# A change to a kernel

A Trainium2 kernel in Tile. Each change is traced through the code before it is run; then its result is given, and at the end why.

## The reference

~~~python
import numpy as np
import jax
import jax.numpy as jnp
def _softmax(x, axis=-1):
    return jax.nn.softmax(x, axis=axis)
def _gelu(x):
    return jax.nn.gelu(x, approximate=True)
def _silu(x):
    return jax.nn.silu(x)
def _sigmoid(x):
    return jax.nn.sigmoid(x)
def _layernorm(x, axis=-1, eps=1e-5):
    m = jnp.mean(x, axis=axis, keepdims=True)
    v = jnp.var(x, axis=axis, keepdims=True)
    return (x - m) / jnp.sqrt(v + eps)
def _scatter_add(tgt, idx, src, axis=0):
    return tgt.at[idx].add(src)
def _segment_sum(src, seg, n):
    return jax.ops.segment_sum(src, seg, n)
kernel_name = 'mk_adj_preln_d2_adj_512_87f22c'
def setup_inputs(seed: int = 0):
    np.random.seed(seed)
    _w = jnp.asarray
    def _rec_inputs():
        import jax
        import jax.numpy as jnp
        _gk = jax.random.key(seed)
        x = -0.0002928 + 1 * jax.random.normal(jax.random.fold_in(_gk, 1), (64, 256, 512), jnp.float32)
        _w = (1.0 + jnp.arange(256, dtype=jnp.float32)) ** -0.5
        _w = _w / _w.mean()
        _pij = jnp.clip(0.015625 * _w[:, None] * _w[None, :], 0.0, 1.0)
        _a = jax.random.uniform(jax.random.fold_in(_gk, 2), (64, 256, 256)) < _pij
        adj = _a
        return x, adj
    x, adj = _rec_inputs()
    def _L0_gnn_setup():
        import jax, jax.numpy as jnp
        import numpy as np
        QUERY_DIM = 512
        HEADS = 4
        DIM_HEAD = 64
        INNER = HEADS * DIM_HEAD
        B, N = (4, 2048)
        key = jax.random.key(seed)
        ks = jax.random.split(key, 6)
        s = 1.0 / np.sqrt(QUERY_DIM)
        x = jax.random.normal(ks[0], (B, N, QUERY_DIM), dtype=jnp.float32)
        adjacency_mask = jax.random.randint(ks[1], (B, N, N), 0, 2) > 0
        Wq = jax.random.normal(ks[2], (QUERY_DIM, INNER), dtype=jnp.float32) * s
        Wk = jax.random.normal(ks[3], (QUERY_DIM, INNER), dtype=jnp.float32) * s
        Wv = jax.random.normal(ks[4], (QUERY_DIM, INNER), dtype=jnp.float32) * s
        Wo = jax.random.normal(ks[5], (INNER, QUERY_DIM), dtype=jnp.float32) * (1.0 / np.sqrt(INNER))
        bo = jnp.zeros((QUERY_DIM,), dtype=jnp.float32)
        return {'x': x, 'adjacency_mask': adjacency_mask, 'Wq': Wq, 'Wk': Wk, 'Wv': Wv, 'Wo': Wo, 'bo': bo}
    _L0_gnn_all = _L0_gnn_setup()
    _L0_gnn_in = {k: v for k, v in _L0_gnn_all.items() if k in ('Wq', 'Wk', 'Wv', 'Wo', 'bo', )}
    del _L0_gnn_all
    def _L1_gnn_setup():
        import jax, jax.numpy as jnp
        import numpy as np
        EMB = 512
        HEADS = 8
        HEAD_DIM = 64
        INNER = HEADS * HEAD_DIM
        B, S = (2, 2048)
        SCALE = HEAD_DIM ** (-0.5)
        MIN_SCORE = -1000000000.0
        LN_EPS = 1e-05
        key = jax.random.key(seed)
        ks = jax.random.split(key, 6)
        x = jax.random.normal(ks[0], (B, S, EMB), dtype=jnp.float32)
        graph_mask = jax.random.uniform(ks[1], (B, S, S)) < 0.05
        gamma = jnp.ones((EMB,), jnp.float32)
        beta = jnp.zeros((EMB,), jnp.float32)
        w_qkv = jax.random.normal(ks[2], (3 * INNER, EMB), jnp.float32) * EMB ** (-0.5)
        w_out = jax.random.normal(ks[3], (EMB, INNER), jnp.float32) * INNER ** (-0.5)
        b_out = jnp.zeros((EMB,), jnp.float32)
        return {'x': x, 'graph_mask': graph_mask, 'gamma': gamma, 'beta': beta, 'w_qkv': w_qkv, 'w_out': w_out, 'b_out': b_out}
    _L1_gnn_all = _L1_gnn_setup()
    _L1_gnn_in = {k: v for k, v in _L1_gnn_all.items() if k in ('gamma', 'beta', 'w_qkv', 'w_out', 'b_out', )}
    del _L1_gnn_all
    return {
        "x": x,
        "adj": adj,
        "L0_gnn_Wq": _L0_gnn_in["Wq"],
        "L0_gnn_Wk": _L0_gnn_in["Wk"],
        "L0_gnn_Wv": _L0_gnn_in["Wv"],
        "L0_gnn_Wo": _L0_gnn_in["Wo"],
        "L0_gnn_bo": _L0_gnn_in["bo"],
        "L1_gnn_gamma": _L1_gnn_in["gamma"],
        "L1_gnn_beta": _L1_gnn_in["beta"],
        "L1_gnn_w_qkv": _L1_gnn_in["w_qkv"],
        "L1_gnn_w_out": _L1_gnn_in["w_out"],
        "L1_gnn_b_out": _L1_gnn_in["b_out"],
    }
def reference(x, adj, L0_gnn_Wq, L0_gnn_Wk, L0_gnn_Wv, L0_gnn_Wo, L0_gnn_bo, L1_gnn_gamma, L1_gnn_beta, L1_gnn_w_qkv, L1_gnn_w_out, L1_gnn_b_out):
    import jax
    import jax.numpy as jnp
    def _L0_gnn_ref(x, adjacency_mask, Wq, Wk, Wv, Wo, bo):
        import jax, jax.numpy as jnp
        import numpy as np
        QUERY_DIM = 512
        HEADS = 4
        DIM_HEAD = 64
        INNER = HEADS * DIM_HEAD
        B, N = (4, 2048)
        scale = DIM_HEAD ** (-0.5)
        def split_heads(t):
            b, n, _ = t.shape
            return t.reshape(b, n, HEADS, DIM_HEAD).transpose(0, 2, 1, 3)
        q = split_heads(x @ Wq)
        k = split_heads(x @ Wk)
        v = split_heads(x @ Wv)
        sim = jnp.einsum('bhid,bhjd->bhij', q, k) * scale
        neg = -jnp.finfo(sim.dtype).max
        sim = jnp.where(adjacency_mask[:, None, :, :], sim, neg)
        attn = jax.nn.softmax(sim, axis=-1)
        out = jnp.einsum('bhij,bhjd->bhid', attn, v)
        out = out.transpose(0, 2, 1, 3).reshape(x.shape[0], x.shape[1], INNER)
        return out @ Wo + bo
    def _L1_gnn_ref(x, graph_mask, gamma, beta, w_qkv, w_out, b_out):
        import jax, jax.numpy as jnp
        import numpy as np
        EMB = 512
        HEADS = 8
        HEAD_DIM = 64
        INNER = HEADS * HEAD_DIM
        B, S = (2, 2048)
        SCALE = HEAD_DIM ** (-0.5)
        MIN_SCORE = -1000000000.0
        LN_EPS = 1e-05
        bsz, seq_len, _ = x.shape
        mu = jnp.mean(x, axis=-1, keepdims=True)
        var = jnp.mean(jnp.square(x - mu), axis=-1, keepdims=True)
        h = (x - mu) * jax.lax.rsqrt(var + LN_EPS) * gamma + beta
        qkv = h @ w_qkv.T
        q, k, v = jnp.split(qkv, 3, axis=-1)
        q = q.reshape(bsz, seq_len, HEADS, HEAD_DIM)
        k = k.reshape(bsz, seq_len, HEADS, HEAD_DIM)
        v = v.reshape(bsz, seq_len, HEADS, HEAD_DIM)
        scores = jnp.einsum('bihd,bjhd->bhij', q, k) * SCALE
        eye = jnp.eye(seq_len, dtype=bool)[None]
        mask = graph_mask | eye
        scores = jnp.where(mask[:, None], scores, MIN_SCORE)
        probs = jax.nn.softmax(scores, axis=-1)
        out = jnp.einsum('bhij,bjhd->bihd', probs, v)
        out = out.reshape(bsz, seq_len, INNER)
        return out @ w_out.T + b_out
    h = jnp.maximum(_layernorm(x, axis=-1), 0.0)
    x = x + _L0_gnn_ref(h, adj, L0_gnn_Wq, L0_gnn_Wk, L0_gnn_Wv, L0_gnn_Wo, L0_gnn_bo)
    h = jnp.maximum(_layernorm(x, axis=-1), 0.0)
    x = x + _L1_gnn_ref(h, adj, L1_gnn_gamma, L1_gnn_beta, L1_gnn_w_qkv, L1_gnn_w_out, L1_gnn_b_out)
    return x
~~~

## The kernel

This version passes the check below.

~~~python
from contextlib import ExitStack
import concourse.bass as bass
import concourse.tile as tile
from concourse import mybir
from concourse.masks import make_identity
from concourse._compat import with_exitstack
FP = mybir.dt.float32
BF = mybir.dt.bfloat16
U8 = mybir.dt.uint8
I32 = mybir.dt.int32
AF = mybir.ActivationFunctionType
ALU = mybir.AluOpType
EPS = 1e-5
BIG = 1e30
SMAX = 3e38
LIMIT = 1e20
@with_exitstack
def general_path(
    ctx: ExitStack,
    tc: tile.TileContext,
    x: bass.AP,
    adj: bass.AP,
    wq: bass.AP,
    wk: bass.AP,
    wv: bass.AP,
    wo: bass.AP,
    bo: bass.AP,
    gamma: bass.AP,
    beta: bass.AP,
    w_qkv: bass.AP,
    w_out: bass.AP,
    b_out: bass.AP,
    out: bass.AP,
):
    nc = tc.nc
    P = 128
    B, N, D = x.shape
    DH = 64
    G = 2
    NIC = N // P
    NT = G * NIC
    T = G * N
    NC = D // P
    I0 = wq.shape[1]
    I1 = w_out.shape[1]
    PR0, PR1 = I0 // P, I1 // P
    SCALE = DH ** -0.5
    const = ctx.enter_context(tc.tile_pool(name="gconst", bufs=1))
    io = ctx.enter_context(tc.tile_pool(name="gio", bufs=1))
    act = ctx.enter_context(tc.tile_pool(name="gact", bufs=1))
    sm = ctx.enter_context(tc.tile_pool(name="gsm", bufs=2))
    stat = ctx.enter_context(tc.tile_pool(name="gstat", bufs=2))
    ps_sc = ctx.enter_context(tc.tile_pool(name="gps_sc", bufs=3, space=bass.MemoryType.PSUM))
    ps_pt = ctx.enter_context(tc.tile_pool(name="gps_pt", bufs=2, space=bass.MemoryType.PSUM))
    ps_mm = ctx.enter_context(tc.tile_pool(name="gps_mm", bufs=3, space=bass.MemoryType.PSUM))
    ident = const.tile([P, P], FP, name="ident")
    make_identity(nc, ident)
    offdiag = const.tile([P, NIC, N], FP, name="offdiag")
    nc.gpsimd.memset(offdiag, 1.0)
    for t in range(NIC):
        nc.gpsimd.tensor_scalar(
            offdiag[:, t, t * P:(t + 1) * P], ident, -1.0, 1.0, op0=ALU.mult, op1=ALU.add
        )
    mhalf = const.tile([P, NT], FP, name="mhalf")
    nc.gpsimd.memset(mhalf, -0.5)
    wqkv0 = const.tile([P, NC, 3, I0], FP, name="wqkv0")
    for k, w in enumerate((wq, wk, wv)):
        nc.scalar.dma_start(wqkv0[:, :, k, :], w.rearrange("(c p) o -> p c o", p=P))
    wo0 = const.tile([P, PR0, D], FP, name="wo0")
    nc.scalar.dma_start(wo0, wo.rearrange("(c p) o -> p c o", p=P))
    def row(v, name):
        t = const.tile([P, D], FP, name=name)
        nc.scalar.dma_start(t, bass.AP(tensor=v.tensor, offset=v.offset, ap=[[0, P], [1, D]]))
        return t
    bo_b = row(bo, "bo_b")
    bout_b = row(b_out, "bout_b")
    gb = const.tile([P, 2, NC], FP, name="gb")
    wqkv1 = const.tile([P, NC, 3 * I1], FP, name="wqkv1")
    wo1 = const.tile([P, PR1, D], FP, name="wo1")
    def late_weights():
        gbr = const.tile([2 * NC, P], FP, name="gbr")
        nc.scalar.dma_start(gbr[:NC], gamma.rearrange("(c p) -> c p", p=P))
        nc.scalar.dma_start(gbr[NC:], beta.rearrange("(c p) -> c p", p=P))
        pg = ps_mm.tile([P, 2, NC], FP, name="mm")
        nc.tensor.transpose(pg.rearrange("p a c -> p (a c)"), gbr, ident[:2 * NC, :2 * NC])
        nc.vector.tensor_copy(gb, pg)
        for src, dst in ((w_qkv, wqkv1), (w_out, wo1)):
            rows, nin = src.shape[0] // P, src.shape[1] // P
            for r0 in range(0, rows, 4):
                wr = act.tile([P, 4, src.shape[1]], FP, name="wr", tag=("h1", "oT1")[r0 // 4 % 2])
                nc.scalar.dma_start(wr, src[r0 * P:(r0 + 4) * P].rearrange("(r p) i -> p r i", p=P))
                for c in range(nin):
                    pw = ps_mm.tile([P, 4 * P], FP, name="mm")
                    for r in range(4):
                        nc.tensor.transpose(
                            pw[:, r * P:(r + 1) * P], wr[:, r, c * P:(c + 1) * P], ident
                        )
                    nc.vector.tensor_copy(dst[:, c, r0 * P:(r0 + 4) * P], pw)
    def moments(src, name):
        mv = stat.tile([P, NT, 2], FP, name=name)
        for t in range(NT):
            bs = stat.tile([P, 6], FP, name="bs")
            nc.vector.bn_stats(bs, src[:, t, :])
            nc.vector.bn_aggr(mv[:, t, :], bs)
        return mv
    def rsqrt(var, name):
        r = stat.tile([P, NT], FP, name=name)
        nc.gpsimd.tensor_tensor(r, var, mhalf, ALU.pow)
        return r
    def center_scale(dst, src, mv, r):
        for t in range(NT):
            nc.vector.tensor_scalar(
                dst[:, t, :], src[:, t, :], mv[:, t, 0:1], r[:, t:t + 1],
                op0=ALU.subtract, op1=ALU.mult,
            )
    def transposed(h, name, evacuate):
        hT = act.tile([P, NC, T], FP, name=name)
        for c in range(NC):
            ph = ps_mm.tile([P, T], FP, name="mm")
            for t in range(NT):
                nc.tensor.transpose(ph[:, t * P:(t + 1) * P], h[:, t, c * P:(c + 1) * P], ident)
            evacuate(hT[:, c, :], ph, c)
        return hT
    def project(hT, w, inner, lyr):
        pairs = inner // P
        qT = act.tile([P, pairs, T], FP, name=f"qT{lyr}")
        kT = act.tile([P, pairs, T], FP, name=f"kT{lyr}")
        v = act.tile([P, NT, inner], FP, name=f"v{lyr}")
        for pr in range(pairs):
            for k, dst in ((0, qT), (1, kT)):
                pp = ps_mm.tile([P, T], FP, name="mm")
                for c in range(NC):
                    nc.tensor.matmul(
                        pp, w(c, k)[:, pr * P:(pr + 1) * P], hT[:, c, :],
                        start=(c == 0), stop=(c == NC - 1),
                    )
                nc.scalar.copy(dst[:, pr, :], pp)
        for t in range(NT):
            pv = ps_mm.tile([P, T], FP, name="mm")
            for c in range(NC):
                nc.tensor.matmul(
                    pv[:, :inner], hT[:, c, t * P:(t + 1) * P], w(c, 2),
                    start=(c == 0), stop=(c == NC - 1),
                )
            nc.scalar.copy(v[:, t, :], pv[:, :inner])
        return qT, kT, v
    def probs(qT, kT, neg, g, pr):
        sc = [ps_sc.tile([P, NIC, N], FP, name="sc") for _ in range(2)]
        for ic in range(NIC):
            for e in range(2):
                rows = slice(e * DH, (e + 1) * DH)
                i0 = g * N + ic * P
                nc.tensor.matmul(
                    sc[e][:, ic, :], qT[rows, pr, i0:i0 + P], kT[rows, pr, g * N:(g + 1) * N],
                    start=True, stop=True,
                )
        pm = sm.tile([P, 2, NIC, N], FP, name="pm")
        st = stat.tile([P, 3, 2, NIC], FP, name="st")
        for e in range(2):
            for ic in range(NIC):
                nc.vector.tensor_tensor_reduce(
                    out=pm[:, e, ic, :], in0=sc[e][:, ic, :], in1=neg[:, g * NIC + ic, :],
                    scale=-SCALE, scalar=SMAX, op0=ALU.add, op1=ALU.min,
                    accum_out=st[:, 0, e, ic:ic + 1],
                )
                nc.scalar.activation(
                    pm[:, e, ic, :], pm[:, e, ic, :], AF.Exp,
                    bias=st[:, 0, e, ic:ic + 1], scale=-1.0,
                    accum_out=st[:, 1, e, ic:ic + 1],
                )
            nc.vector.reciprocal(st[:, 2, e, :], st[:, 1, e, :])
            for ic in range(NIC):
                nc.vector.tensor_scalar(
                    pm[:, e, ic, :], pm[:, e, ic, :], st[:, 2, e, ic:ic + 1], None, op0=ALU.mult
                )
        return pm
    def weigh(pm, v, oT, g, pr):
        pT = sm.tile([P, 2, NIC, N], FP, name="pT")
        for e in range(2):
            pp = ps_pt.tile([P, NIC, N], FP, name="pt")
            for jc in range(NIC):
                for ic in range(NIC):
                    nc.tensor.transpose(
                        pp[:, jc, ic * P:(ic + 1) * P], pm[:, e, ic, jc * P:(jc + 1) * P], ident
                    )
            nc.vector.tensor_copy(pT[:, e], pp)
        po = ps_mm.tile([P, T], FP, name="mm")
        for jc in range(NIC):
            for e in range(2):
                c0 = pr * P + e * DH
                nc.tensor.matmul(
                    po[e * DH:(e + 1) * DH, :N], v[:, g * NIC + jc, c0:c0 + DH], pT[:, e, jc, :],
                    start=(jc == 0), stop=(jc == NIC - 1),
                )
        nc.scalar.copy(oT[:, pr, g * N:(g + 1) * N], po[:, :N])
    def attend(qkv, neg, pairs, lyr):
        qT, kT, v = qkv
        oT = act.tile([P, pairs, T], FP, name=f"oT{lyr}")
        units = [(g, pr) for g in range(G) for pr in range(pairs)]
        pending = []
        for u in units:
            pending.append((probs(qT, kT, neg, *u), u))
            if len(pending) > 2:
                pm, w = pending.pop(0)
                weigh(pm, v, oT, *w)
        for pm, w in pending:
            weigh(pm, v, oT, *w)
        return oT
    def combine(oT, w, pairs, res):
        for t in range(NT):
            po = ps_mm.tile([P, T], FP, name="mm")
            for pr in range(pairs):
                nc.tensor.matmul(
                    po[:, :D], oT[:, pr, t * P:(t + 1) * P], w[:, pr, :],
                    start=(pr == 0), stop=(pr == pairs - 1),
                )
            nc.vector.tensor_tensor(res[:, t, :], po[:, :D], res[:, t, :], ALU.add)
    def prepare(xt, ad):
        n0 = io.tile([P, NT, N], FP, name="n0")
        nc.gpsimd.tensor_scalar(n0, ad, -1.0, BIG, op0=ALU.add, op1=ALU.mult)
        n1 = io.tile([P, NT, N], FP, name="n1")
        for g in range(G):
            nc.gpsimd.tensor_tensor(
                n1[:, g * NIC:(g + 1) * NIC, :], n0[:, g * NIC:(g + 1) * NIC, :], offdiag, ALU.mult
            )
        mv = moments(xt, "mv0")
        ve = stat.tile([P, NT], FP, name="ve0")
        nc.vector.tensor_scalar(ve, mv[:, :, 1], EPS, None, op0=ALU.add)
        h = act.tile([P, NT, D], FP, name="h0")
        center_scale(h, xt, mv, rsqrt(ve, "r0"))
        for t in range(NT):
            nc.gpsimd.tensor_tensor(xt[:, t, :], xt[:, t, :], bo_b, ALU.add)
        hT = transposed(
            h, "hT0", lambda d, p, c: nc.scalar.activation(d, p, AF.Relu)
        )
        qkv = project(hT, lambda c, k: wqkv0[:, c, k, :], I0, 0)
        return n0, n1, qkv
    def layer1_front(x1):
        mv = moments(x1, "mv1")
        ge = act.tile([P, NT, D], FP, name="h1")
        for t in range(NT):
            nc.vector.tensor_scalar(
                ge[:, t, :], x1[:, t, :], mv[:, t, 0:1], 0.0, op0=ALU.subtract, op1=ALU.max
            )
        mg = moments(ge, "mg")
        ve = stat.tile([P, NT], FP, name="ve1")
        nc.vector.tensor_scalar(ve, mv[:, :, 1], EPS, EPS, op0=ALU.add, op1=ALU.mult)
        nc.vector.tensor_tensor(ve, ve, mg[:, :, 1], ALU.add)
        center_scale(ge, ge, mg, rsqrt(ve, "r1"))
        for t in range(NT):
            nc.gpsimd.tensor_tensor(x1[:, t, :], x1[:, t, :], bout_b, ALU.add)
        return ge
    def layer1_project(ge):
        hT = transposed(
            ge, "hT1",
            lambda d, p, c: nc.vector.tensor_scalar(
                d, p, gb[:, 0, c:c + 1], gb[:, 1, c:c + 1], op0=ALU.mult, op1=ALU.add
            ),
        )
        return project(hT, lambda c, k: wqkv1[:, c, k * I1:(k + 1) * I1], I1, 1)
    late_weights()
    with tc.For_i(0, B, G) as first:
        graphs = bass.ds(first, G)
        xt = io.tile([P, NT, D], FP, name="xt")
        nc.sync.dma_start(xt, x[graphs].rearrange("g (t p) d -> p (g t) d", p=P))
        ad = io.tile([P, NT, N], U8, name="ad")
        nc.sync.dma_start(ad, adj[graphs].rearrange("g (t p) j -> p (g t) j", p=P))
        n0, n1, qkv0 = prepare(xt, ad)
        oT0 = attend(qkv0, n0, PR0, 0)
        combine(oT0, wo0, PR0, xt)
        qkv1 = layer1_project(layer1_front(xt))
        oT1 = attend(qkv1, n1, PR1, 1)
        combine(oT1, wo1, PR1, xt)
        nc.sync.dma_start(out[graphs].rearrange("g (t p) d -> p (g t) d", p=P), xt)
@with_exitstack
def fast_path(
    ctx: ExitStack,
    tc: tile.TileContext,
    x: bass.AP,
    adj: bass.AP,
    wq: bass.AP,
    wk: bass.AP,
    wv: bass.AP,
    wo: bass.AP,
    bo: bass.AP,
    gamma: bass.AP,
    beta: bass.AP,
    w_qkv: bass.AP,
    w_out: bass.AP,
    b_out: bass.AP,
    out: bass.AP,
    ident: bass.AP,
    extremes: bass.AP,
):
    nc = tc.nc
    P = 128
    B, N, D = x.shape
    DH = 64
    G = 2
    NSTEP = B // G
    NIC = N // P
    NT = G * NIC
    T = G * N
    NC = D // P
    I0 = wq.shape[1]
    I1 = w_out.shape[1]
    PR0, PR1 = I0 // P, I1 // P
    SCALE = DH ** -0.5
    const = ctx.enter_context(tc.tile_pool(name="const", bufs=1))
    io = ctx.enter_context(tc.tile_pool(name="io", bufs=2))
    act = ctx.enter_context(tc.tile_pool(name="act", bufs=1))
    sm = ctx.enter_context(tc.tile_pool(name="sm", bufs=2))
    stat = ctx.enter_context(tc.tile_pool(name="stat", bufs=4))
    dram = ctx.enter_context(tc.tile_pool(name="dram", bufs=2, space=bass.MemoryType.DRAM))
    ps_sc = ctx.enter_context(tc.tile_pool(name="ps_sc", bufs=4, space=bass.MemoryType.PSUM))
    ps_mm = ctx.enter_context(tc.tile_pool(name="ps_mm", bufs=1, space=bass.MemoryType.PSUM))
    ctx.enter_context(tc.manual_schedule(engines={mybir.EngineType.PE, mybir.EngineType.DVE, mybir.EngineType.Activation, mybir.EngineType.Pool}))
    banks, held = ["m0", "m1", "m2", "m3"], set()
    def mm_tile(shape, dt=FP, hold=False):
        tag = next(b for b in banks if b not in held)
        banks.remove(tag)
        banks.append(tag)
        if hold:
            held.add(tag)
        return ps_mm.tile(shape, dt, name="mm", tag=tag)
    identb = const.tile([P, P], BF, name="identb")
    nc.vector.tensor_copy(identb, ident)
    offdiag = const.tile([P, G, P], BF, name="offdiag")
    for g in range(G):
        nc.vector.tensor_scalar(offdiag[:, g, :], ident, -1.0, 1.0, op0=ALU.mult, op1=ALU.add)
    ones = const.tile([P, 32], FP, name="ones")
    nc.vector.memset(ones, 1.0)
    mhalf = const.tile([P, NT], FP, name="mhalf")
    nc.gpsimd.memset(mhalf, -0.5)
    NB = 7
    A_OF = {(0, 0): 0, (0, 1): 1, (1, 0): 2, (1, 1): 3}
    B_OF = ((0, 8, 7), (1, 3, 1))
    O_OF = ((0, 6, 5), (1, 3, 1))
    PRODUCT = {1: (0, 0), 2: (1, 1), 3: (6, 2), 4: (3, 6), 5: (2, 3), 6: (4, 4), 7: (5, 5)}
    def weight_sum(eng, w, i):
        n, a, b, op = (
            (5, 0, 2, ALU.subtract), (2, 2, 3, ALU.add), (4, 2, 0, ALU.subtract), (6, 1, 4, ALU.subtract),
        )[i]
        eng.tensor_tensor(w[:, n], w[:, a], w[:, b], op)
    def act_sums0(b, eng=nc.gpsimd):
        eng.tensor_tensor(b[:, 3], b[:, 7 if b.shape[1] > NB else 5], b[:, 0], ALU.subtract)
    def act_sums1(b, eng=nc.gpsimd):
        eng.tensor_tensor(b[:, 4], b[:, 2], b[:, 3], ALU.subtract)
        eng.tensor_tensor(b[:, 5], b[:, 2], b[:, 7 if b.shape[1] > NB else 5], ALU.subtract)
        eng.tensor_tensor(b[:, 6], b[:, 1], b[:, 4], ALU.subtract)
    H0, H1, HD = I0 // 2, I1 // 2, D // 2
    HC, HP0, HP1 = NC // 2, PR0 // 2, PR1 // 2
    wqk0 = const.tile([P, NB, HC, 2, H0], FP, name="wqk0")
    wv0 = const.tile([P, NC, I0], FP, name="wv0")
    wo0 = const.tile([P, NB, HP0, HD], FP, name="wo0")
    wqkv1 = const.tile([P, NB, HC, 3, H1], FP, name="wqkv1")
    wo1 = const.tile([P, NB, HP1, HD], FP, name="wo1")
    bo_b = const.tile([P, D], FP, name="bo_b")
    bout_b = const.tile([P, D], FP, name="bout_b")
    gb = const.tile([P, 2, NC], FP, name="gb")
    def first_weights():
        for i in range(2):
            for k, w in enumerate((wq, wk)):
                nc.sync.dma_start(
                    wqk0[:, 2 * i:2 * i + 2, :, k, :].rearrange("p j c o -> p (j c) o"),
                    w[:, i * H0:(i + 1) * H0].rearrange("(c p) o -> p c o", p=P),
                )
        nc.scalar.dma_start(wv0, wv.rearrange("(c p) o -> p c o", p=P))
        for i in range(2):
            nc.scalar.dma_start(
                wo0[:, 2 * i:2 * i + 2].rearrange("p j c o -> p (j c) o"),
                wo[:, i * HD:(i + 1) * HD].rearrange("(c p) o -> p c o", p=P),
            )
        for v, t in ((bo, bo_b), (b_out, bout_b)):
            nc.scalar.dma_start(t, bass.AP(tensor=v.tensor, offset=v.offset, ap=[[0, P], [1, D]]))
        gbr = sm.tile([2 * NC, P], FP, name="gbr", tag="inv", bufs=1)
        nc.scalar.dma_start(gbr[:NC], gamma.rearrange("(c p) -> c p", p=P))
        nc.scalar.dma_start(gbr[NC:], beta.rearrange("(c p) -> c p", p=P))
        return gbr
    def gamma_beta(gbr):
        pg = mm_tile([P, 2, NC])
        nc.tensor.transpose(pg.rearrange("p a c -> p (a c)"), gbr, ident[:2 * NC, :2 * NC])
        nc.vector.tensor_copy(gb, pg)
    def weight_loads():
        pair = act.tile([P, 2, 4, D], FP, name="wr", tag="oT1")
        blocks = [
            pair[:, 0], pair[:, 1],
            act.tile([P, 4, D], FP, name="wr", tag="v1"), io.tile([P, 4, D], FP, name="wr", tag="xt"),
        ]
        for n, wr in enumerate(blocks):
            src, r0 = (w_qkv, 4 * n) if n < 3 else (w_out, 0)
            nc.scalar.dma_start(wr, src[r0 * P:(r0 + 4) * P].rearrange("(r p) i -> p r i", p=P))
        return blocks
    def weight_block(wr, n, c):
        pw = mm_tile([P, 4 * P])
        for r in range(4):
            nc.tensor.transpose(pw[:, r * P:(r + 1) * P], wr[:, r, c * P:(c + 1) * P], ident)
        for i in range(2):
            blk = A_OF[i, c // HC]
            dst = wqkv1[:, blk, c % HC, n, :] if n < 3 else wo1[:, blk, c % HC, :]
            copy = nc.vector.tensor_copy if i == 0 and c % 2 == 0 else nc.scalar.copy
            copy(dst, pw[:, i * H1:(i + 1) * H1])
    S = [dict() for _ in range(NSTEP)]
    def load_h(s):
        h = act.tile([P, NT, D], FP, name="h")
        src = x[s * G:(s + 1) * G].rearrange("g (t p) d -> p (g t) d", p=P)
        if s == 0:
            for t in range(NT):
                nc.sync.dma_start(h[:, t, :], src[:, t, :])
        else:
            nc.sync.dma_start(h, src)
        ad = io.tile([P, NT, N], U8, name="ad", bufs=1)
        nc.sync.dma_start(ad, adj[s * G:(s + 1) * G].rearrange("g (t p) j -> p (g t) j", p=P))
        S[s].update(h=h, ad=ad)
    def load_x(s):
        xt = io.tile([P, NT, D], FP, name="xt")
        nc.sync.dma_start(xt, x[s * G:(s + 1) * G].rearrange("g (t p) d -> p (g t) d", p=P))
        S[s]["xt"] = xt
    def first_bias(s):
        xt = S[s]["xt"]
        for t in range(NT):
            nc.gpsimd.tensor_tensor(xt[:, t, :], xt[:, t, :], bo_b, ALU.add)
    def adjacency_cast(s):
        S[s]["adb"] = act.tile([P, NT, N], BF, name="adb", tag="ab")
        nc.gpsimd.tensor_copy(S[s]["adb"], S[s]["ad"])
    def neighbours(s, g):
        st = S[s]
        if g == 0:
            st["any"] = stat.tile([P, NT], BF, name="any_of", bufs=2)
        rows = slice(g * NIC, (g + 1) * NIC)
        nc.vector.tensor_reduce(
            st["any"][:, rows], st["ad"][:, rows], axis=mybir.AxisListType.X, op=ALU.max
        )
    def spread_neighbours(s):
        row = dram.tile([NT, P], BF, name="row")
        nc.sync.dma_start(row.rearrange("t p -> p t"), S[s]["any"])
        ne = S[s]["ne"] = act.tile([P, T], BF, name="ne")
        nc.sync.dma_start(ne, bass.AP(tensor=row.tensor, offset=row.offset, ap=[[0, P], [1, T]]))
    def adjacency_turn(s):
        adb = S[s]["adb"]
        pa = mm_tile([P, NIC, G, N], BF)
        for g in range(G):
            for kc in range(NIC):
                for ic in range(NIC):
                    nc.tensor.transpose(
                        pa[:, kc, g, ic * P:(ic + 1) * P],
                        adb[:, g * NIC + ic, kc * P:(kc + 1) * P], identb,
                    )
        S[s]["adT"] = act.tile([P, NIC, G, N], BF, name="adT", tag="ab")
        nc.scalar.copy(S[s]["adT"], pa)
    def masks(s):
        st = S[s]
        adT = st["adT"]
        n1 = st["n1"] = act.tile([P, NIC, G, N], BF, name="n1", bufs=3)
        n0 = st["n0"] = act.tile([P, NIC, G, N], BF, name="n0")
        nc.gpsimd.tensor_scalar(n1, adT, -1.0, BIG, op0=ALU.add, op1=ALU.mult)
        for kc in range(NIC):
            nc.gpsimd.tensor_tensor(
                n0[:, kc].rearrange("p g n -> p (g n)"),
                n1[:, kc].rearrange("p g n -> p (g n)"), st["ne"], ALU.mult,
            )
        for kc in range(NIC):
            v = n1[:, kc, :, kc * P:(kc + 1) * P]
            nc.gpsimd.tensor_tensor(v, v, offdiag, ALU.mult)
    def moments(mv, src, t):
        bs = stat.tile([P, 6], FP, name="bs", bufs=2)
        nc.vector.bn_stats(bs, src[:, t, :])
        nc.vector.bn_aggr(mv[:, t, 0:2], bs)
    def row_scales(s, var):
        st = S[s]
        st["r"] = stat.tile([P, NT], FP, name="r", bufs=2)
        st["mr"] = stat.tile([P, NT], FP, name="mr", bufs=2)
        nc.gpsimd.tensor_tensor(st["r"], var, mhalf, ALU.pow)
        nc.gpsimd.tensor_scalar(
            st["mr"], st["mean"][:, :, 0], -1.0, 0.0, op0=ALU.mult, op1=ALU.add
        )
        nc.gpsimd.tensor_tensor(st["mr"], st["mr"], st["r"], ALU.mult)
    def scale_row(s, t):
        h, r, mr = S[s]["h"], S[s]["r"][:, t:t + 1], S[s]["mr"][:, t:t + 1]
        if s == 0 and t % 2:
            nc.vector.tensor_scalar(h[:, t, :], h[:, t, :], r, mr, op0=ALU.mult, op1=ALU.add)
        else:
            nc.scalar.activation(h[:, t, :], h[:, t, :], AF.Identity, bias=mr, scale=r)
    def norm0(s, t):
        st = S[s]
        if t == 0:
            st["mean"] = stat.tile([P, NT, 2], FP, name="mv0", bufs=2)
        moments(st["mean"], st["h"], t)
        if t == NT - 1:
            ve = stat.tile([P, NT], FP, name="ve", bufs=2)
            nc.gpsimd.tensor_scalar(
                ve, st["mean"][:, :, 1], EPS, 1.0, op0=ALU.add, op1=ALU.mult
            )
            row_scales(s, ve)
    NORM1 = (2, 3, 0, 1)
    def norm1(s, k):
        st, x1, t = S[s], S[s]["xt"], NORM1[k]
        if k == 0:
            st["mv"] = stat.tile([P, NT, 3], FP, name="mv1", bufs=2)
            st["mean"] = stat.tile([P, NT, 2], FP, name="mg", bufs=2)
            st["h"] = act.tile([P, NT, D], FP, name="h")
        mv, h = st["mv"], st["h"]
        moments(mv, x1, t)
        nc.scalar.mul(mv[:, t, 2:3], mv[:, t, 0:1], -1.0)
        nc.scalar.activation(h[:, t, :], x1[:, t, :], AF.Relu, bias=mv[:, t, 2:3])
    def second_bias(s, t):
        x1 = S[s]["xt"]
        nc.gpsimd.tensor_tensor(x1[:, t, :], x1[:, t, :], bout_b, ALU.add)
    def norm1_rest(s, k):
        st, t = S[s], NORM1[k]
        mv, mg, h = st["mv"], st["mean"], st["h"]
        moments(mg, h, t)
        if k == NT - 1:
            ve = stat.tile([P, NT], FP, name="ve", bufs=2)
            nc.gpsimd.tensor_scalar(ve, mv[:, :, 1], EPS, EPS, op0=ALU.add, op1=ALU.mult)
            nc.gpsimd.tensor_tensor(ve, ve, mg[:, :, 1], ALU.add)
            row_scales(s, ve)
    def transpose_h(s, lyr, c):
        st = S[s]
        if c == 0:
            st["hT"] = act.tile([P, NB + 1, HC, N], FP, name="hT")
        ph = mm_tile([P, G, N])
        pv = ph.rearrange("p g n -> p (g n)")
        for t in range(NT):
            nc.tensor.transpose(pv[:, t * P:(t + 1) * P], st["h"][:, t, c * P:(c + 1) * P], ident)
        b0, b1, step = B_OF[c // HC]
        dst = st["hT"][:, b0:b1:step, c % HC, :]
        if lyr == 0:
            nc.scalar.activation(dst, ph, AF.Relu)
        else:
            nc.scalar.activation(
                dst, ph, AF.Identity, bias=gb[:, 1, c:c + 1], scale=gb[:, 0, c:c + 1]
            )
    def evacuate(n, bank, region):
        r11, r12, r21, r22 = region
        add = nc.vector.tensor_tensor
        if n == 1:
            nc.scalar.copy(r21, bank)
        elif n == 6:
            add(r21, bank, r21, ALU.add)
        elif n == 5:
            add(r22, bank, r21, ALU.add)
        elif n == 7:
            add(r22, bank, r22, ALU.add)
        elif n == 2:
            nc.scalar.copy(r11, bank)
        elif n == 3:
            add(r12, bank, r21, ALU.add)
        else:
            add(r21, bank, r21, ALU.add)
    def accumulate(n, bank, region, u, last):
        r11, r12, r21, r22 = region
        add = nc.vector.tensor_tensor
        if n == 1:
            nc.scalar.copy(u, bank)
        elif n == 6:
            add(u, bank, u, ALU.add)
        elif n in (5, 7):
            add(r22, bank, r22, ALU.add)
        elif n == 2:
            add(r11, bank, r11, ALU.add)
        elif n == 4:
            add(r21, bank, r21, ALU.add)
        else:
            add(r12, bank, r12, ALU.add)
        sums = SUM_U_LAST if last else SUM_U
        if n in sums:
            r = region[sums[n]]
            (nc.vector if last else nc.gpsimd).tensor_tensor(r, r, u, ALU.add)
    SUM_U = {7: 3, 3: 1, 4: 2}
    SUM_U_LAST = {6: 1, 7: 3, 4: 2}
    SHARED = {2: 1, 4: 7, 3: 5}
    def bank_of(st, key, n, width):
        if n not in SHARED:
            hold = n in SHARED.values()
            bank = mm_tile([P, 2, width], hold=hold)
            if hold:
                st[key, n] = bank, banks[-1]
            return bank, True
        bank, tag = st.pop((key, SHARED[n]))
        held.remove(tag)
        banks.remove(tag)
        banks.append(tag)
        return bank, False
    def project_qk(s, lyr, a, n):
        st = S[s]
        half, w = (PR0, PR1)[lyr] // 2, (wqk0, wqkv1)[lyr]
        if n == 1:
            for pr in (a, a + half):
                st["qk", lyr, pr] = sm.tile([P, 2, T], FP, name="qk", bufs=2)
        t0, t1 = st["qk", lyr, a], st["qk", lyr, a + half]
        bank, first = bank_of(st, ("qk", a), n, N)
        wa, ba = PRODUCT[n]
        for k in range(2):
            for c in range(HC):
                nc.tensor.matmul(
                    bank[:, k, :], w[:, wa, c, k, a * P:(a + 1) * P], st["hT"][:, ba, c, :],
                    start=first and (k, c) == (0, 0), stop=(k, c) == (1, HC - 1),
                    skip_group_check=True,
                )
        def rest():
            evacuate(n, bank, (t0[:, :, :N], t0[:, :, N:], t1[:, :, :N], t1[:, :, N:]))
            if lyr == 0 and n in (3, 4):
                t = t0 if n == 3 else t1
                nc.gpsimd.tensor_tensor(t[:, 0, :], t[:, 0, :], st["ne"], ALU.mult)
        return rest
    def token_rows(out_tile, width):
        return [
            out_tile[:, j * NIC:(j + 1) * NIC, i * width:(i + 1) * width]
            for i in range(2) for j in range(2)
        ]
    def project_v0(s, t):
        st = S[s]
        if t == 0:
            st["v0"] = act.tile([P, NT, I0], FP, name="v0")
        bank = mm_tile([P, I0])
        for c in range(NC):
            b0, _, step = B_OF[c // HC]
            i = t % NIC * P
            nc.tensor.matmul(
                bank, st["hT"][:, b0 + t // NIC * step, c % HC, i:i + P], wv0[:, c, :],
                start=(c == 0), stop=(c == NC - 1),
            )
        return lambda: nc.scalar.copy(st["v0"][:, t, :], bank)
    def project_v1(s, n):
        st = S[s]
        if n == 1:
            st["v1"] = act.tile([P, NT, I1], FP, name="v1")
        bank, first = bank_of(st, "v", n, H1)
        wa, ba = PRODUCT[n]
        for t in range(NIC):
            for c in range(HC):
                nc.tensor.matmul(
                    bank[:, t, :], st["hT"][:, ba, c, t * P:(t + 1) * P], wqkv1[:, wa, c, 2, :],
                    start=first and (t, c) == (0, 0), stop=(t, c) == (NIC - 1, HC - 1),
                    skip_group_check=True,
                )
        return lambda: evacuate(n, bank, token_rows(st["v1"], H1))
    def combine(s, lyr, n):
        st = S[s]
        if n == 1:
            st["u"] = sm.tile([P, NIC, HD], FP, name="u", bufs=1)
        oT, w, half = st[f"oT{lyr}"], (wo0, wo1)[lyr], (HP0, HP1)[lyr]
        bank, first = bank_of(st, "c", n, HD)
        wa, ba = PRODUCT[n]
        for t in range(NIC):
            for c in range(half):
                nc.tensor.matmul(
                    bank[:, t, :], oT[:, ba, c, t * P:(t + 1) * P], w[:, wa, c, :],
                    start=first and (t, c) == (0, 0), stop=(t, c) == (NIC - 1, half - 1),
                    skip_group_check=True,
                )
        last = (s, lyr) == (NSTEP - 1, 1)
        return lambda: accumulate(n, bank, token_rows(st["xt"], HD), st["u"], last)
    def store_block(s, i, j):
        rows, cols = slice(j * NIC, (j + 1) * NIC), slice(i * HD, (i + 1) * HD)
        nc.sync.dma_start(
            out[s * G + j, :, cols].rearrange("(t p) d -> p t d", p=P), S[s]["xt"][:, rows, cols]
        )
    def store(s):
        nc.sync.dma_start(
            out[s * G:(s + 1) * G].rearrange("g (t p) d -> p (g t) d", p=P), S[s]["xt"]
        )
    units = [0]
    def scores(s, lyr, pr):
        st = S[s]
        qk = st.pop(("qk", lyr, pr))
        sc = [[ps_sc.tile([P, NIC, N], FP, name="sc") for e in range(2)] for g in range(G)]
        for g in range(G):
            for kc in range(NIC):
                for e in range(2):
                    rows = slice(e * DH, (e + 1) * DH)
                    k0 = g * N + kc * P
                    nc.tensor.matmul(
                        sc[g][e][:, kc, :], qk[rows, 1, k0:k0 + P],
                        qk[rows, 0, g * N:(g + 1) * N], start=True, stop=True,
                    )
        p = [sm.tile([P, G, NIC, N], FP, name="p", bufs=4) for _ in range(2)]
        pd = sm.tile([P, 2, G, N], FP, name="pd", bufs=1)
        st["sc", lyr, pr], st["p", lyr, pr] = sc, (p, pd)
    def mask_scores(s, lyr, pr, g):
        st = S[s]
        sc, (p, pd), neg = st["sc", lyr, pr][g], st["p", lyr, pr], st[f"n{lyr}"]
        for e in range(2):
            nc.vector.tensor_tensor(p[e][:, g], sc[e], neg[:, :, g, :], ALU.add)
    def exponentials(s, lyr, pr, g):
        p, pd = S[s]["p", lyr, pr]
        for e in range(2):
            nc.scalar.activation(p[e][:, g], p[e][:, g], AF.Exp, scale=SCALE)
    def engine_of(s, lyr, pr):
        return nc.vector if (s, lyr) == (NSTEP - 1, 1) and pr in (1, 3) else nc.gpsimd
    def key_halves(s, lyr, pr, e):
        p, pd = S[s]["p", lyr, pr]
        engine_of(s, lyr, pr).tensor_tensor(pd[:, e], p[e][:, :, 0, :], p[e][:, :, 1, :], ALU.add)
    def weigh(s, lyr, pr, first):
        st = S[s]
        p, pd = st.pop(("p", lyr, pr))
        po = ps_sc.tile([P, G, N], FP, name="sc")
        for g in range(G):
            for kc in range(NIC):
                for r0 in range(0, P, 32):
                    nc.tensor.matmul(
                        po[r0:r0 + 32, g, :],
                        st[f"v{lyr}"][:, g * NIC + kc, pr * P + r0:pr * P + r0 + 32],
                        p[r0 // DH][:, g, kc, :], start=(kc == 0), stop=(kc == NIC - 1),
                    )
        if lyr == 0:
            if first:
                st["oT0"] = act.tile([P, NB, HP0, N], FP, name="oT0")
        elif first:
            st["oT1"] = act.tile([P, NB, HP1, N], FP, name="oT1")
        half = (HP0, HP1)[lyr]
        b0, b1, step = O_OF[pr // half]
        dst = st[f"oT{lyr}"][:, b0:b1:step, pr % half, :]
        nc.scalar.copy(dst, po)
        sums = mm_tile([P, N])
        for g in range(G):
            for e in range(2):
                r0 = 32 * (2 * g + e)
                nc.tensor.matmul(
                    sums[r0:r0 + 32, :], ones, pd[:, e, g, :], start=True, stop=True
                )
        st["dst", lyr, pr] = dst, sums
    def invert(s, lyr, pr):
        st = S[s]
        dst, sums = st["dst", lyr, pr]
        inv = sm.tile([P, N], FP, name="inv", bufs=1)
        for i in range(2):
            nc.vector.reciprocal(inv[:, i * P:(i + 1) * P], sums[:, i * P:(i + 1) * P])
        nc.vector.tensor_tensor_reduce(
            out=sums, in0=sums, in1=inv, scale=1.0, scalar=0.0, op0=ALU.add, op1=ALU.max,
            accum_out=extremes[:, units[0]:units[0] + 1],
        )
        units[0] += 1
        invb = sm.tile([P, G, N], FP, name="invb", bufs=1)
        for g in range(G):
            for e in range(2):
                r0 = 32 * (2 * g + e)
                for d0 in range(e * DH, (e + 1) * DH, 32):
                    queue = nc.scalar if d0 % DH and (s, lyr, pr) == (NSTEP - 1, 1, 3) else nc.sync
                    queue.dma_start(invb[d0:d0 + 32, g, :], inv[r0:r0 + 32, :])
        st["dst", lyr, pr] = dst, invb
    def normalise(s, lyr, pr):
        dst, invb = S[s].pop(("dst", lyr, pr))
        engine_of(s, lyr, pr).tensor_tensor(dst, dst, invb, ALU.mult)
    PERIOD = 6.2
    LAST = 0.001
    events = []
    def at(period, place, fn, *args):
        events.append((period * PERIOD + place, len(events), fn, args))
    def at_dense(period, place, length, fn, *args):
        rest = []
        at(period, place, lambda: rest.append(fn(*args)))
        at(period, place + length - LAST, lambda: rest[0]())
    def at_set(period, place, order, fn, *args):
        for i, n in enumerate(order):
            at_dense(period, place + i / 7, 1 / 7, fn, *args, n)
    SET = (1, 6, 5, 2, 7, 3, 4)
    SETC = (1, 5, 2, 6, 7, 3, 4)
    SETC0 = (1, 6, 5, 2, 7, 3, 4)
    def visit(period, w, prev, cur):
        w -= 0.0003
        if 0 <= prev[0] < NSTEP:
            at(period, w, weigh, *prev)
            last = prev[:2] == (NSTEP - 1, 1)
            at(period, w + (0.05 if last and prev[2] in (1, 3) else 0), invert, *prev[:3])
            at(period, w + (0.63 if prev[1:3] == (1, 1) else 0.55), normalise, *prev[:3])
        if 0 <= cur[0] < NSTEP:
            at(period, w, scores, *cur)
            at(period, w, mask_scores, *cur, 0)
            at(period, w + 0.05, exponentials, *cur, 0)
            at(period, w + 1 / 7, mask_scores, *cur, 1)
            at(period, w + 0.18, exponentials, *cur, 1)
            at(period, w + 0.2, key_halves, *cur, 0)
            at(period, w + 0.3, key_halves, *cur, 1)
    AT_C0, AT_Q0, AT_V0, AT_H1, AT_C1 = 3.0, 3.64, 4.64, 5.2, 5.201
    for s in range(-1, NSTEP):
        p = s
        if s >= 0:
            visit(p, 0.0, (s + 1, 0, 0, True), (s + 1, 0, 1))
            visit(p, 1.0, (s + 1, 0, 1, False), (s, 1, 0))
        visit(p, 2.0, (s, 1, 0, True), (s, 1, 2))
        visit(p, 3.0, (s, 1, 2, False), (s, 1, 1))
        visit(p, AT_Q0, (s, 1, 1, False), (s, 1, 3))
        if s >= 0:
            visit(p, AT_V0, (s, 1, 3, False), (s + 2, 0, 0))
    visit(-2, AT_V0, (-1, 0, 0, True), (0, 0, 0))
    visit(-2, AT_H1, (0, 0, 0, True), (0, 0, 1))
    visit(-2, AT_H1 + 0.67, (0, 0, 1, False), (-1, 0, 0))
    visit(-1, 2.3, (-1, 0, 0, False), (1, 0, 0))
    for s in range(NSTEP):
        p = s - 2
        if s == 1:
            p -= 3.93 / PERIOD
        at(p - 1 if s != 1 else -2, 5.7 if s != 1 else 3.2, load_h, s)
        at(p, (2.9, 2.4)[s] if s < 2 else 0.2, adjacency_cast, s)
        for t in range(NT):
            at(p, 0.5 + 0.4 * t if s != 1 else 1.8 + 0.2 * t, norm0, s, t)
            at(p, 2.3 + 0.1 * t if s != 1 else 2.6 + 0.1 * t, scale_row, s, t)
        for g in range(G):
            at(p, (1.8, 2.7)[s] if s < 2 else 0.58 + 0.14 * g, neighbours, s, g)
        at(p, (1.81, 2.71)[s] if s < 2 else 0.75, spread_neighbours, s)
        at(p, (3.146, 3.584)[s] if s < 2 else 2.2, adjacency_turn, s)
        at(p, (3.3, 3.727)[s] if s < 2 else 2.75, masks, s)
        for c in range(NC):
            at(p, AT_C0 + 0.001 * c, transpose_h, s, 0, c)
        at(p, AT_C0 + 0.1, lambda s=s: act_sums0(S[s]["hT"]))
        at(p, AT_C0 + (0.2 if s < 2 else 0.35), lambda s=s: act_sums1(S[s]["hT"]))
        at_set(p, AT_Q0 if s != 1 else 3.3, SET, project_qk, s, 0, 0)
        for t in range(NT):
            at_dense(p, AT_V0 + 0.14 * t, 0.14, project_v0, s, t)
        p = s - 1
        if s == 0:
            p -= 2.23 / PERIOD
        at(p, 1.0 if s else 0.0, load_x, s)
        at(p, 1.8 if s else 0.8, first_bias, s)
        place = 1.75 if s else 2.48
        at(p, place, lambda s=s: act_sums0(S[s]["oT0"]))
        at(p, place + 0.01, lambda s=s: act_sums1(S[s]["oT0"]))
        for i, n in enumerate(SETC0):
            at_dense(p, AT_C0 + 0.14 + i / 14, 1 / 14, combine, s, 0, n)
        for t in range(NT):
            at(p, (3.8, 3.82, 3.94, 3.96)[t], norm1, s, t)
            at(p, (4.08, 4.1, 4.22, 4.24)[t], norm1_rest, s, t)
            at(p, 4.0 + 0.08 * t, second_bias, s, t)
            at(p, 4.6 + 0.1 * t, scale_row, s, t)
        for c in range(NC):
            at(p, AT_H1 + 0.0001 * c, transpose_h, s, 1, c)
        at(p, AT_C1 + 0.15, lambda s=s: act_sums0(S[s]["hT"]))
        at(p, AT_C1 + 0.5, lambda s=s: act_sums1(S[s]["hT"]))
        p = s
        at_set(p, 0.0, SET, project_qk, s, 1, 0)
        at_set(p, 1.0, SET, project_v1, s)
        at_set(p, 2.0, SET, project_qk, s, 1, 1)
        at(p, 4.55, lambda s=s: act_sums0(S[s]["oT1"], engine_of(s, 1, 1)))
        if s < NSTEP - 1:
            at(p, AT_C1 + 0.1, lambda s=s: act_sums1(S[s]["oT1"]))
            at_set(p, AT_C1, SETC, combine, s, 1)
            at(p, 6.3, store, s)
        else:
            at(p, AT_C1 + 0.4, lambda s=s: act_sums1(S[s]["oT1"], nc.vector))
            at_set(p, AT_C1, (1, 5, 2, 3, 6, 7, 4), combine, s, 1)
            for n, (i, j) in enumerate(((0, 0), (0, 1), (1, 1), (1, 0))):
                at(p, AT_C1 + (3, 6, 6, 7)[n] / 7, store_block, s, i, j)
    gbr, blocks = [], []
    at(-3, 5.71, lambda: gbr.append(first_weights()))
    for i in range(4):
        at(-2, 2.75, weight_sum, nc.vector, wqk0, i)
        at(-2, AT_V0, weight_sum, nc.vector, wo0, i)
    at(-2, 3.5, lambda: blocks.extend(weight_loads()))
    at(-2, AT_V0 + 0.2, lambda: gamma_beta(gbr[0]))
    for i in range(16):
        place = 3.3 - 3.93 + 1 / 7 - 0.0005 if i < 4 else 0.2 + 0.07 * i if i < 8 else 1.34 + 0.1 * (i - 8)
        at(-1, place, lambda i=i: weight_block(blocks[i // 4], i // 4, i % 4))
    for i in range(4):
        at(-1, 0.1 + 0.01 * i, weight_sum, nc.vector, wqkv1[:, :, :, 0, :], i)
        at(-1, 1.0 + 0.01 * i, weight_sum, nc.vector, wqkv1[:, :, :, 1, :], i)
        at(0, 0.2 + i / 7, weight_sum, nc.vector, wqkv1[:, :, :, 2, :], i)
        at(0, 1.3 + 0.5 * i, weight_sum, nc.gpsimd, wo1, i)
    for _, _, fn, args in sorted(events, key=lambda e: e[:2]):
        fn(*args)
def kernel_body(tc, *args):
    nc = tc.nc
    B, N, _ = args[0].shape
    P = 128
    with tc.tile_pool(name="guard", bufs=1) as guard:
        extremes = guard.tile([P, B // 2 * 6], FP, name="extremes")
        ident = guard.tile([P, P], FP, name="ident")
        make_identity(nc, ident)
        fast_path(tc, *args, ident, extremes)
        safe = guard.tile([1, 1], I32, name="safe")
        with tc.tile_pool(name="gps", bufs=1, space=bass.MemoryType.PSUM) as ps:
            top = guard.tile([P, 1], FP, name="top")
            nc.vector.tensor_reduce(top, extremes, axis=mybir.AxisListType.X, op=ALU.max)
            row = ps.tile([1, P], FP, name="row")
            nc.tensor.transpose(row, top, ident)
            all_top = guard.tile([1, 1], FP, name="all_top")
            nc.vector.tensor_reduce(all_top, row, axis=mybir.AxisListType.X, op=ALU.max)
            nc.vector.tensor_scalar(safe, all_top, LIMIT, None, op0=ALU.is_le)
        flag = nc.values_load(safe[0:1, 0:1], min_val=0, max_val=1, skip_runtime_bounds_check_because="a comparison gives 0 or 1")
        with tc.If(flag < 1):
            general_path(tc, *args)
_INS = ['x', 'adj', 'L0_gnn_Wq', 'L0_gnn_Wk', 'L0_gnn_Wv', 'L0_gnn_Wo', 'L0_gnn_bo',
        'L1_gnn_gamma', 'L1_gnn_beta', 'L1_gnn_w_qkv', 'L1_gnn_w_out', 'L1_gnn_b_out']
_OUTS = [((64, 256, 512), 'float32')]
def kernel(**inputs):
    import numpy as _np
    import concourse.bacc as _bacc
    import concourse.tile as _tile
    from concourse import mybir as _mybir
    from concourse.bass_utils import run_bass_kernel_spmd as _run
    nc = _bacc.Bacc("TRN2", target_bir_lowering=False, num_devices=1)
    arrays, args = {}, []
    for name in _INS:
        a = _np.ascontiguousarray(inputs[name])
        arrays[f"in_{name}_dram"] = a
        args.append(nc.dram_tensor(f"in_{name}_dram", a.shape, _mybir.dt.from_np(a.dtype), kind="ExternalInput").ap())
    for i, (shape, dtype) in enumerate(_OUTS):
        dt = _mybir.dt.from_np(_np.dtype(dtype))
        args.append(nc.dram_tensor(f"out_{i}_dram", shape, dt, kind="ExternalOutput").ap())
    with _tile.TileContext(nc) as tc:
        kernel_body(tc, *args)
    r = _run(nc, [arrays], core_ids=[0])
    got = tuple(r.results[0][f"out_{i}_dram"] for i in range(len(_OUTS)))
    return got[0]
~~~

## The check

Each version is built for the chip and then run in the instruction-level simulator with its race detector on. The run must end, and the outputs must be finite and agree with the reference within bounds. A version can fail by a data race, a semaphore race, a deadlock, NaN or inf, wrong values, a read of memory that it has not written, or a refusal by the build. The simulator fills memory that was never written with NaN and refuses most reads of bytes that still belong to an earlier tile. Tile gives a tile its slot at its first write; tiles of one tag take their slots in the order in which the code first writes them, while other ready work may be reordered; a deadlock over slots is found when the kernel is built.

## Change 1, to the kernel above

~~~diff
--- before.py
+++ after.py
@@ -770,8 +770,8 @@
             at(period, w, mask_scores, *cur, 0)
             at(period, w + 0.05, exponentials, *cur, 0)
             at(period, w + 1 / 7, mask_scores, *cur, 1)
-            at(period, w + 0.18, exponentials, *cur, 1)
-            at(period, w + 0.2, key_halves, *cur, 0)
+            at(period, w + 0.22, exponentials, *cur, 1)
+            at(period, w + 0.23, key_halves, *cur, 0)
             at(period, w + 0.3, key_halves, *cur, 1)
     AT_C0, AT_Q0, AT_V0, AT_H1, AT_C1 = 3.0, 3.64, 4.64, 5.2, 5.201
     for s in range(-1, NSTEP):
@@ -820,9 +820,9 @@
         for i, n in enumerate(SETC0):
             at_dense(p, AT_C0 + 0.14 + i / 14, 1 / 14, combine, s, 0, n)
         for t in range(NT):
-            at(p, (3.8, 3.82, 3.94, 3.96)[t], norm1, s, t)
-            at(p, (4.08, 4.1, 4.22, 4.24)[t], norm1_rest, s, t)
-            at(p, 4.0 + 0.08 * t, second_bias, s, t)
+            at(p, (3.79, 3.8, 3.93, 3.94)[t], norm1, s, t)
+            at(p, (4.075, 4.22, 4.23, 4.36)[t], norm1_rest, s, t)
+            at(p, AT_V0 + 0.01 * t, second_bias, s, t)
             at(p, 4.6 + 0.1 * t, scale_row, s, t)
         for c in range(NC):
             at(p, AT_H1 + 0.0001 * c, transpose_h, s, 1, c)
~~~

### Trace

1. The diff in order. Hunk 1, in `visit`: `exponentials` for g=1 moves from w+0.18 to w+0.22, and `key_halves` e=0 from w+0.2 to w+0.23. These touch `p` (4 slots) and `pd` (1 slot). Hunk 2: `norm1` moves to 3.79/3.8/3.93/3.94, `norm1_rest` to 4.075/4.22/4.23/4.36, and `second_bias` from 4.0+0.08t to 4.64+0.01t. These touch `xt`, `h`, `mv1`, `mg`, `bs`, `ve`, `r` and `mr`. No shape, operand, engine or allocation call changes.

2. What a moved event can break: `sorted(events, key=lambda e: e[:2])` fixes the code order, and the manual schedule keeps it on PE, DVE, Activation and Pool. A fault can therefore come from a reader ahead of its writer in that list, an in-place rewrite ahead of a reader of the old rows, or a new tile placed ahead of the last reader of the tile whose slot it takes. Cross-engine waits for tracked tile accesses come from Tile.

3. Does `key_halves` e=0 still follow both exponentials? It reads `p[e][:, :, 0, :]` over both g. g=0 is exponentiated at w+0.05 and g=1 at w+0.22; the sums come at w+0.23 and w+0.3. `mask_scores` g=1 is at w+1/7=0.143, before its exponential. The order holds with no tie.

4. Does `weigh` still come after? It reads `p` and `pd` at the next visit. Start-up visits: -2·6.2+4.64=-7.76, then -7.2 and -6.53, then -6.2+2.3=-3.9. The tightest gap is 0.56, and the sums end at +0.3. In steady state the places are 0, 1, 2, 3, 3.64, 4.64, 6.2, so the least gap is 0.64. Last step: `engine_of` gives DVE for pr 1 and 3, and visit 4.64 still weighs after 3.64+0.3. `pd` has one slot, but its old tile is last read by `weigh` at w, listed before the new sums. Closed.

5. Can the later exponential on Activation form a cycle? Evacuations listed between w+0.18 and w+0.22 now precede it, such as `nc.scalar.copy` of a combine bank. Those need matmuls of other products and none reads this unit's g=1 `p`. The score banks are freed by `mask_scores`, which did not move. Neither moved function calls `mm_tile`, so bank rotation and `held` are unchanged.

6. Is `xt` complete for `norm1`? Combine layer 0 runs at 3.14+i/14; its last rest is at 3.14+0.5-0.001=3.639, including the Pool `SUM_U` additions. The first `norm1` is at 3.79. For s=0 the whole block shifts by -2.23, so the distances hold.

7. Does `second_bias` overwrite rows before statistics or Relu have read them? `norm1` reads row `NORM1[k]`=2,3,0,1 at 3.79, 3.8, 3.93, 3.94. The bias takes rows 0..3 at 4.64..4.67, after all four. `norm1_rest` reads `h`, not `xt`. The next writer is combine layer 1 in period s at 5.201, a period later, so `bout_b` is added before the store at 6.3. For s=0 the bias is at -8.43+4.64=-3.79 and combine at 5.201. Addition order on `xt` is unchanged.

8. Do `norm1_rest` inputs exist? k=0 at 4.075 follows 3.79; k=1 at 4.22 follows 3.8; k=2 at 4.23 follows 3.93; k=3 at 4.36 follows 3.94. k=3 is last, so `row_scales` sees all of `mg` and `mv`. `r` and `mr` are produced at 4.36; `scale_row` first reads at 4.6 and last at 4.9, with the transposes from 5.2. The margin shrank to 0.24 but stays positive.

9. Slots. `h` has one slot: `h` of s+1 layer 0 is last read by transposes at 3.0 to 3.003 in period s-1, and layer 1 `h` is first written at 3.79. It ends at 5.2003, before `load_h` at 5.7. Start: s=1 transposes at -10.13+3.0=-7.13; s=0 Relu at -8.43+3.79=-4.64, transposed at -3.23; `load_h(2)` at -0.5. `r`, `mr` and `ve` have two slots; layer 0 makes them at 1.7 and reads to 2.6, clear of 4.36 to 4.9. `bs` is written and consumed back to back on DVE.

10. `xt` slots: `load_x(s+2)` at (s+1, 1.0) comes after `store` of s at (s, 6.3), which is (s+1, 0.1). The later bias does not extend that life.

11. Weighing: the riskiest access is the `scale_row` read of `r`/`mr` at 4.6 after the delayed `norm1_rest` at 4.36, closed by `if k == NT - 1` placing `row_scales` there. Every moved event keeps its producers before and consumers after; arithmetic is the same. The forecast is a pass.

Verdict before the run: it passes the check (chance of passing: 95 in 100).

### Result

The version passed the check. It also gave the right result on a Trainium2 chip.

## Why change 1 passed

A near version produced NaN or inf:

~~~text
NonfiniteError: inv_383 has 640 nonfinite elements, 1.953125%
~~~

From that version to this one:

~~~diff
--- before.py
+++ after.py
@@ -772,5 +772,5 @@
             at(period, w + 1 / 7, mask_scores, *cur, 1)
             at(period, w + 0.22, exponentials, *cur, 1)
-            at(period, w + 0.2, key_halves, *cur, 0)
+            at(period, w + 0.23, key_halves, *cur, 0)
             at(period, w + 0.3, key_halves, *cur, 1)
     AT_C0, AT_Q0, AT_V0, AT_H1, AT_C1 = 3.0, 3.64, 4.64, 5.2, 5.201
~~~

The place that could most easily break is the order of two users of `p`. `key_halves` e=0 reads both graphs of `p[0]` into `pd`. Graph 1 there becomes exponentials only through `exponentials(..., 1)`, now at w+0.22. `at(period, w + 0.23, key_halves, *cur, 0)` keeps the sum behind it; before the change 0.18 and 0.2 did the same. The deciding rule comes from the code: `events` sorted by place fixes which value of `p` a reader gets.

The near version had 0.22 against 0.2, so the e=0 sum took graph 1's raw masked scores. No access is unordered; the sum reads written but unexponentiated data. In layer 0, a query without neighbours has its q and its mask multiplied by `st["ne"]`, so its raw scores are 0. `exponentials` would make them 1. Their denominator is then 0, and `nc.vector.reciprocal` gives inf in `inv`.

The message fits: 640 is 1.953125% of 128 × 256 = 32768. For g=1, e=0, `r0 = 32 * (2 * g + e)` selects 32 rows, 64 to 95, so 640 is likely 20 such queries × 32 rows. The count of queries itself is not printed.

The trace in hindsight. The forecast was right. Step 3 decided it: it set graph 1's exponential at w+0.22 against sums at w+0.23 and w+0.3, the pair the near version reverses. Recounted and sound: the 0.56 start-up gap in step 4, 3.639 in step 6, -3.79 in step 7, the 0.24 margin in step 8, and -7.13, -4.64, -3.23 and -0.5 in step 9. Step 11 named the `r`/`mr` read as riskiest; the near run shows the narrower 0.01 margin of step 3 to be a real failure point. The pass settles the slot and cycle doubts of steps 5, 9 and 10 for the simulator; the chip run gave the right result separately.

To carry over. When a sorted event list moves an in-place update such as an exponential, check that the place of each reader that needs the updated value is still later than the update for every slice it reads; tracked dependencies preserve whichever order is written, right or wrong.
